# A change to a kernel

A Trainium2 kernel in raw Bass. Each change is traced through the code before it is run; then its result is given, and at the end why.

## The inputs

From the reference program:

~~~python
kernel_name = 'mk_adaln_d1_jaxref_r4_9f3fa3'
~~~

The reference program's inputs, by name, type and shape:

~~~text
L0_attn_x: float32 [1, 4096, 256]
L0_attn_mem: float32 [64, 256]
L0_attn_wq: float32 [256, 256]
L0_attn_wk: float32 [256, 256]
L0_attn_wv: float32 [256, 256]
L0_attn_wo: float32 [256, 256]
L0_attn_w1: float32 [1024, 256]
L0_attn_b1: float32 [1024]
L0_attn_w2: float32 [256, 1024]
L0_attn_b2: float32 [256]
L0_attn_lin1: float32 [256, 256]
L0_attn_lin2: float32 [256, 256]
L0_attn_alpha: float32 []
L0_attn_theta: float32 []
L0_ffn_wg: float32 [64, 256]
L0_ffn_shared_w1: float32 [1536, 256]
L0_ffn_shared_w2: float32 [256, 768]
L0_ffn_expert_w1: float32 [64, 1536, 256]
L0_ffn_expert_w2: float32 [64, 256, 768]
L0_c: float32 [1, 256]
L0_wmod: float32 [256, 1536]
~~~

## The kernel

This version passes the check below. Parts that the changes do not touch are left out, as marked.

~~~python
import math
from contextlib import ExitStack
import concourse.bass as bass
from concourse import mybir
F32 = mybir.dt.float32
F32R = mybir.dt.float32r
BF16 = mybir.dt.bfloat16
I32 = mybir.dt.int32
U32 = mybir.dt.uint32
ALU = mybir.AluOpType
ACT = mybir.ActivationFunctionType
AX = mybir.AxisListType.X
P = 128
D = 256
DC = D // P
HID = 1024
HC = HID // P
# ... lines 18 to 20 left out
TOKENS = 4096
TILES = TOKENS // P
CH = 512
TPC = CH // P
CHUNKS = TOKENS // CH
# ... lines 26 to 28 left out
FFN = 768
FC = FFN // P
CAP = 160
# ... lines 32 to 39 left out
def wait_past(engine, sem, value):
    if isinstance(value, int) and value <= 0:
        return
    engine.wait_ge(sem, value)
# ... lines 44 to 46 left out
def flat(a):
    names = "abcd"[:len(a.shape) - 1]
    return a.rearrange(f"p {' '.join(names)} -> p ({' '.join(names)})")
def mm_split(nc, out, w, x, first, last):
    pairs = ((w[0], x[0]), (w[0], x[1]), (w[1], x[0]))
    for i, (a, b) in enumerate(pairs):
        ins = nc.tensor.matmul(out, a, b, start=first and i == 0, stop=last and i == 2, skip_group_check=True)
    return ins
# ... lines 55 to 79 left out
def shared_buffers(nc, ctx, inner):
    def sb(where, name, shape, dt=F32):
        return where.enter_context(nc.sbuf_tensor(name, shape, dt))
    return {
        "mod": sb(ctx, "mod", [P, 6, D]),
        "ident": sb(ctx, "ident", [P, P]),
        "early": sb(ctx, "early", [P, HC * CH]),
        "last_row": sb(ctx, "last_row", [P, TPC, ROW]),
        "last_index": sb(ctx, "last_index", [P, TPC, TOPK], U32),
        "w1T": [sb(inner, f"w1T_{part}", [P, DC, HID], F32R) for part in ("high", "low")],
        "w2T": [sb(inner, f"w2T_{part}", [P, HC, D], F32R) for part in ("high", "low")],
        "b1c": sb(inner, "b1c", [P, HC]),
        "b2c": sb(inner, "b2c", [P, DC]),
        "pair": [sb(inner, f"pair_{part}", [P, HC, P], F32R) for part in ("high", "low")],
# ... lines 94 to 96 left out
def cut(pair, *at):
    return tuple(t[at] for t in pair)
def memory_stage(nc, T, buf, psum, S):
    with ExitStack() as ctx:
        def sb(name, shape, dt=F32):
            return ctx.enter_context(nc.sbuf_tensor("a_" + name, shape, dt))
        def split(name, shape):
            return sb(name + "_high", shape, F32R), sb(name + "_low", shape, F32R)
        w1T, w2T, mod, ident, b1c, b2c = (buf[k] for k in ("w1T", "w2T", "mod", "ident", "b1c", "b2c"))
        wqk = sb("wqk", [P, 2, DC, D])
        wv = split("wv", [P, DC, D])
        woT = sb("woT", [P, DC, D])
        w2n = split("w2n", [P, DC, HID])
# ... lines 110 to 132 left out
        xms = [split(f"xm{q}", [P, D]) for q in range(4)]
        xT = sb("xT", [P, DC, P])
        xTs = split("xT", [P, DC, P])
        qT = split("qT", [P, DC, P])
        kT = split("kT", [P, DC, 2, P])
# ... lines 138 to 154 left out
        es = [split(f"e{p}", [P, D]) for p in range(2)]
        eT = split("eT", [P, DC, P])
        with ExitStack() as at_first:
            raw = [at_first.enter_context(nc.sbuf_tensor(f"a_raw{i}", [P, HID], F32))[:] for i in range(8)]
        dzs = [split(f"dz{p}", [P, HID]) for p in range(2)]
        hsp = [split(f"h{p}", [P, HID]) for p in range(2)]
# ... lines 161 to 167 left out
        def bank(b, n=CH):
# ... lines 169 to 172 left out
        def mm(out, lhsT, rhs, first, last):
            return nc.tensor.matmul(out, lhsT, rhs, start=first, stop=last, skip_group_check=True)
# ... lines 175 to 190 left out
        def _(sp):
# ... lines 192 to 201 left out
            sp.dma_start(wmod[0], T["wmod"][:, :, 0:CH]).then_inc(S("wmod_in0"), 16)
# ... lines 203 to 208 left out
            for j in (1, 2):
                sp.dma_start(wmod[j], T["wmod"][:, :, j * CH:(j + 1) * CH]).then_inc(S(f"wmod_in{j}"), 16)
# ... lines 211 to 262 left out
            sp.dma_start(first_xT(buf).rearrange("p (t d) -> p t d", t=TPC),
                         T["xT"][0:CH, :].rearrange("(t p) d -> p t d", p=P)).then_inc(S("xT_first"), 16)
# ... lines 265 to 351 left out
        def _(act):
            act.wait_ge(S("cond_in"), 16)
            act.activation(cond_s[:], cond[:], ACT.Sigmoid).then_inc(S("cond_s"), 1)
            def weight_high(name, raw, high):
                act.wait_ge(S(name), 16)
                act.copy(high, raw).then_inc(S("w_high"), 1)
            def turned(n):
# ... lines 359 to 361 left out
                act.copy(flat(xT[:]), bank(6, D)).then_inc(S("xT"), 1)
                wait_past(act, S("z_mm"), 2 * n)
                act.copy(flat(xTs[0][:]), bank(6, D)).then_inc(S("xT_high"), 1)
# ... lines 365 to 369 left out
            def error_high(m, pm):
                act.wait_ge(S("e"), m + 1)
                wait_past(act, S("dW_mm"), 4 * m - 4 - 4 * pm)
                act.copy(es[pm][0][:], e[:]).then_inc(S("e_high"), 1)
                act.wait_ge(S("eT_mm"), m + 1)
                wait_past(act, S("dh_mm"), 2 * m)
                act.copy(flat(eT[0][:]), bank(2, D)).then_inc(S("eT_high"), 1)
                wait_past(act, S("swaT_out"), (m - 1) * 16)
                act.copy(flat(swaT[:]), psum[2][:, D:2 * D]).then_inc(S("swaT"), 1)
            def dz_high(m, pm):
# ... lines 380 to 386 left out
                elif not known(m, 2):
                    act.wait_ge(S("stats"), CHUNKS)
                for g in range(2):
                    act.wait_ge(S("dz"), 2 * m + g + 1)
                    act.copy(dzs[pm][0][:, g * CH:(g + 1) * CH], dz[:, g * CH:(g + 1) * CH])\
# ... lines 392 to 394 left out
            def body(n, q, pairs):
# ... lines 396 to 400 left out
                act.copy(flat(qT[0][:]), bank(0, D))
                act.copy(kT[0][:, :, p, :], psum[0][:, D:2 * D].rearrange("p (c t) -> p c t", c=DC))\
# ... lines 403 to 407 left out
                if known(n, 1):
                    act.wait_ge(S("v_mm"), n + 1)
                    wait_past(act, S("o_mm"), n)
                    act.copy(v[:, p, :], bank(1, D)).then_inc(S("v"), 1)
# ... lines 412 to 414 left out
                act.copy(xms[q][0][:], xm[:]).then_inc(S("xm_high"), 1)
# ... lines 416 to 424 left out
                if not known(n, 1):
                    act.wait_ge(S("v_mm"), n + 1)
                    act.copy(v[:, p, :], bank(1, D)).then_inc(S("v"), 1)
# ... lines 428 to 440 left out
                act.copy(flat(probT[:, 2:4, :, :]), bank(2)).then_inc(S("probT_hi"), 1)
                for g in range(2):
                    act.wait_ge(S("hT_mm"), 2 * n + g + 1)
                    wait_past(act, S("pred_mm"), n)
                    act.copy(flat(hT[0][:, 4 * g:4 * g + 4, :]), bank(3 + g)).then_inc(S("hT_high"), 1)
# ... lines 446 to 455 left out
                act.copy(hsp[p][0][:], h[:]).then_inc(S("h_high"), 1)
# ... lines 457 to 467 left out
                act.copy(swa[:], psum[7][:, D:2 * D]).then_inc(S("swa"), 1)
# ... lines 469 to 475 left out
            act.copy(flat(hT[0][:]), first_xT(buf)).then_inc(S("xT_first_high"), 1)
            dz_high(LAST, 0)
            for j in range(4):
                act.wait_ge(S("dW"), 4 * (LAST - 1) + j + 1)
                k, part = j // 2, slice((j % 2) * CH, (j % 2 + 1) * CH)
                act.copy(w1T[0][:, k, part], dW1T[:, k, part]).then_inc(S("w_high"), 1)
            for g in range(4):
                act.wait_ge(S("w2T_mm"), g + 1)
                act.copy(flat(w2T[0][:, 2 * g:2 * g + 2, :]), bank(W2T_AT[g])).then_inc(S("w_high"), 1)
            act.wait_ge(S("w_high"), 14)
        @block.vector
        def _(dve):
# ... lines 488 to 509 left out
            def deviations(call, chunks):
                cols = slice(chunks[0] * TPC, (chunks[-1] + 1) * TPC)
# ... lines 512 to 537 left out
            def grad_z(m):
# ... lines 539 to 542 left out
                for g in range(2):
                    dve.wait_ge(S("dh_mm"), 2 * m + g + 1)
                    dve.tensor_tensor(dz[:, g * CH:(g + 1) * CH], bank((7, 0)[g]), gp[:, g * CH:(g + 1) * CH],
                                      ALU.mult).then_inc(S("dz"), 1)
            def grad_z_low(m, pm):
                for g in range(2):
                    dve.wait_ge(S("dz_high"), 2 * m + g + 1)
                    c = slice(g * CH, (g + 1) * CH)
                    dve.tensor_tensor(dzs[pm][1][:, c], dz[:, c], dzs[pm][0][:, c].bitcast(F32), ALU.subtract)\
                       .then_inc(S("dz_low"), 1)
            def gather_dW(b, into, banks, js=range(4)):
                for j in js:
                    part = into[:, j // 2, (j % 2) * CH:(j % 2 + 1) * CH]
# ... lines 556 to 561 left out
            def body(n, q, pairs):
# ... lines 563 to 590 left out
                for g in range(2):
# ... lines 592 to 594 left out
                    dve.tensor_tensor(zb[:, g * CH:(g + 1) * CH], bank(5 + g), b1row[:, g * CH:(g + 1) * CH], ALU.add)\
# ... lines 596 to 651 left out
                elif known(n, 3) and not known(n, 4):
                    deviations(1, range(1, CHUNKS))
# ... lines 654 to 679 left out
            def w1_low(j):
                k, part = j // 2, slice((j % 2) * CH, (j % 2 + 1) * CH)
# ... lines 682 to 689 left out
            for b, at in ((b1c, slice(0, HC)), (b2c, slice(HC, HC + DC))):
# ... lines 691 to 695 left out
        def _(pe):
            pe.wait_ge(S("ident"), 1)
            def modulations(js):
                pe.wait_ge(S("cond_w"), 1)
                for j in js:
                    pe.wait_ge(S(f"wmod_in{j}"), 16)
                    for k in range(DC):
                        ins = mm(bank(MOD_BANK[j]), cond_w[:, k, :], wmod[j][:, k, :], k == 0, k == DC - 1)
# ... lines 704 to 720 left out
            def backward(m):
# ... lines 722 to 724 left out
                for g in range(2):
                    for k in range(DC):
                        ins = mm_split(nc, bank((7, 0)[g]), cut(eT, slice(None), k, slice(None)),
                                       cut(w2n, slice(None), k, slice(g * CH, (g + 1) * CH)), k == 0, k == DC - 1)
                    ins.then_inc(S("dh_mm"), 1)
            def gradient_w2(b, tiles, banks):
                pe.wait_ge(S("e_low"), b + len(tiles))
                pe.wait_ge(S("h_low"), b + len(tiles))
                for j in range(4):
                    yield j
                    for t in tiles:
                        ins = mm_split(nc, bank(banks[j]),
                                       cut(es[t], slice(None), slice((j // 2) * P, (j // 2 + 1) * P)),
                                       cut(hsp[t], slice(None), slice((j % 2) * CH, (j % 2 + 1) * CH)),
                                       t == tiles[0], t == tiles[-1])
                    ins.then_inc(S("dW_mm"), 1)
            def gradient_w1(b, tiles, banks):
                pe.wait_ge(S("xm_low"), b - 1 + len(tiles))
                pe.wait_ge(S("dz_low"), 2 * (b - 1 + len(tiles)))
                for j in range(4):
                    yield j
                    for t, at in enumerate(tiles):
                        ins = mm_split(nc, bank(banks[j]),
                                       cut(xms[at], slice(None), slice((j // 2) * P, (j // 2 + 1) * P)),
                                       cut(dzs[t], slice(None), slice((j % 2) * CH, (j % 2 + 1) * CH)),
# ... lines 750 to 763 left out
            def values(n):
# ... lines 765 to 768 left out
                for k in range(DC):
                    ins = mm_split(nc, bank(1, D), cut(xTs, slice(None), k, slice(None)),
                                   cut(wv, slice(None), k, slice(None)), k == 0, k == DC - 1)
                ins.then_inc(S("v_mm"), 1)
            def hidden_layer(n, g, ks):
                for k in ks:
                    ins = mm_split(nc, bank(5 + g), cut(xTs, slice(None), k, slice(None)),
                                   cut(w1T, slice(None), k, slice(g * CH, (g + 1) * CH)), k == 0, k == DC - 1)
                if ks[-1] == DC - 1:
                    ins.then_inc(S("z_mm"), 1)
            def body(n, q, pairs):
# ... lines 780 to 784 left out
                for j in range(4):
                    for k in range(DC):
                        ins = mm(psum[0][:, j * P:(j + 1) * P], wqk[:, j // 2, k, (j % 2) * P:(j % 2 + 1) * P],
# ... lines 788 to 798 left out
                for c in range(DC):
                    for i, (left, right) in enumerate(((0, 0), (0, 1), (1, 0))):
                        for b in range(2):
                            rows = slice(b * DH, (b + 1) * DH)
                            ins = mm(psum[3 + b][:, c * D:(c + 1) * D], qT[left][rows, c, :], kT[right][rows, c, :, :],
# ... lines 804 to 845 left out
                for c in range(DC):
                    for t in range(2):
                        for b in range(2):
                            hd = 2 * c + b
                            ins = mm(psum[5][b * DH:(b + 1) * DH, c * P:(c + 1) * P],
# ... lines 851 to 855 left out
                for k in range(HC):
# ... lines 857 to 860 left out
                    ins = mm_split(nc, bank(7, D), cut(hT, slice(None), k, slice(None)),
                                   cut(w2T, slice(None), k, slice(None)), k == 0, k == HC - 1)
# ... lines 863 to 866 left out
                for k in range(DC):
                    ins = mm(psum[7][:, D:2 * D], oT[:, k, :], woT[:, k, :], k == 0, k == DC - 1)
# ... lines 869 to 871 left out
            def last_w1(at, t, first, last):
                for j in range(4):
                    ins = mm_split(nc, bank(3 + j),
                                   cut(xms[at], slice(None), slice((j // 2) * P, (j // 2 + 1) * P)),
                                   cut(dzs[t], slice(None), slice((j % 2) * CH, (j % 2 + 1) * CH)), first, last)
# ... lines 877 to 904 left out
            for g in range(4):
                for j in (2 * g, 2 * g + 1):
                    ins = mm_split(nc, psum[W2T_AT[g]][:, (j % 2) * D:(j % 2 + 1) * D],
                                   cut(hsp[0], slice(None), slice(j * P, (j + 1) * P)),
                                   cut(es[0], slice(None), slice(None)), False, j % 2 == 1)
                ins.then_inc(S("w2T_mm"), 1)
            pe.wait_ge(S("dz_sum"), LAST + 1)
            pe.wait_ge(S("e_sum"), LAST + 1)
            pe.wait_ge(S("dW"), 4 * (LAST - 1) + 1)
            for j in range(HC):
                mm(psum[3][:, j:j + 1], dz_sum[:, j * P:(j + 1) * P], ones[:, 0:1], True, True)
            for j in range(DC):
                ins = mm(psum[3][:, HC + j:HC + j + 1], e_sum[:, j * P:(j + 1) * P], ones[:, 0:1], True, True)
            ins.then_inc(S("db_mm"), 1)
def token_stage(nc, T, buf, psum, S):
    with ExitStack() as ctx:
        def sb(name, shape, dt=F32):
            return ctx.enter_context(nc.sbuf_tensor("b_" + name, shape, dt))
        def split(name, shape):
            return sb(name + "_high", shape, F32R), sb(name + "_low", shape, F32R)
        w1T, w2T, mod, ident, b1c, b2c = (buf[k] for k in ("w1T", "w2T", "mod", "ident", "b1c", "b2c"))
# ... lines 926 to 932 stand in the diff
        token = sb("token", [P, TPC], I32)
        carry = sb("carry", [P, E])
        xT = sb("xT", [P, TPC, D])
        xTs = [t[:].rearrange("p j n -> p (j n)").rearrange("p (t d) -> p t d", t=TPC) for t in buf["pair"]]
        swaT = sb("swaT", [P, TPC, D])
        hidden = buf["early"][:].rearrange("p (j n) -> p j n", j=HC)
        h2 = split("h2", [P, HC, CH])
        om = sb("om", [P, TPC, D])
        g1 = sb("g1", [P, TPC, D])
        g2 = sb("g2", [P, TPC, D])
        x = sb("x", [P, TPC, D])
        x2 = sb("x2", [P, TPC, D])
        stats = sb("stats", [P, TPC, 6])
        moments = sb("moments", [P, TPC, 2])
        rstd = sb("rstd", [P, TPC])
        half = sb("half", [P, TPC])
        hm = sb("hm", [P, TPC, D])
        hT = sb("hT", [P, DC, CH])
        hTs = split("hT", [P, DC, CH])
# ... lines 952 to 958 left out
        chosen = sb("chosen", [P, TPC, E])
        chosen_b = sb("chosen_b", [P, TPC, E], BF16)
        wsum = sb("wsum", [P, TPC])
        wrec = sb("wrec", [P, TPC])
        rank = sb("rank", [P, TPC, E])
        fits = sb("fits", [P, TPC, E])
        slot = sb("slot", [P, TPC, E])
        slot8 = sb("slot8", [P, TPC, TOPK])
        index = sb("index", [P, TPC, TOPK], U32)
        row = sb("row", [P, TPC, ROW])
        def bank(b, n=CH):
            return psum[b][:, 0:n]
        def mm(out, lhsT, rhs, first, last):
            return nc.tensor.matmul(out, lhsT, rhs, start=first, stop=last, skip_group_check=True)
        def wide(a, n):
            return a.unsqueeze(2).to_broadcast([P, TPC, n])
        def rows_of(a):
            return a.unsqueeze(1).to_broadcast([P, TPC, D])
        def block_of(a, k):
# ... lines 978 to 984 stand in the diff
        for t in (row, buf["last_row"], hT):
# ... lines 986 to 992 stand in the diff
        swaT_tiles = T["swaT"].rearrange("(c t p) d -> p (c t) d", p=P, t=TPC)
        out_rows = T["out"][0:TOKENS, :].rearrange("(c t p) d -> p (c t) d", p=P, t=TPC)
        BANK_Z = range(8)
        BANK_FIRST = [3, 4, 5, 6] + W2T_AT
        BANK_SH = [2, 3, 4, 5, 6, 7, 0, 1, 2, 3, 4, 5]
        BANK_END = [2, 3, 4, 5, 0, 1, 6, 7, 2, 3, 4, 5]
        LIST = 16 * TPC * TOPK
        block = ctx.enter_context(nc.Block())
        @block.sync
        def _(sp):
            def tiles(c):
                return bass.ds(c * TPC, TPC)
            def load_xT(c):
                wait_past(sp, S("xT_low"), c - 1)
                sp.dma_start(xT[:], xT_tiles[:, tiles(c), :]).then_inc(S("xT_in"), 16)
            def load_swaT(c):
                wait_past(sp, S("parts"), c)
                sp.dma_start(swaT[:], swaT_tiles[:, tiles(c), :]).then_inc(S("swaT_in"), 16)
            def load(c):
                wait_past(sp, S("x2"), c)
                sp.dma_start(x[:], x_rows[:, tiles(c), :]).then_inc(S("x_in"), 16)
            def store(c):
                sp.wait_ge(S("base"), 2 * c)
                sp.dma_start(out_rows[:, tiles(c - 1), :], base[:]).then_inc(S("base_out"), 16)
            for cols, raw in s1_raw:
                sp.dma_start(raw, T["s1T"].rearrange("p k n -> p (k n)")[:, cols]).then_inc(S("s1_in"), 16)
            load_swaT(0)
            sp.dma_start(linT[:], T["linT"]).then_inc(S("lin_in"), 16)
# ... lines 1021 to 1028 stand in the diff
            with sp.Fori(1, CHUNKS - 2) as c:
                load_xT(c + 2)
                load_swaT(c + 1)
                store(c)
                load(c + 1)
            load_swaT(CHUNKS - 1)
# ... lines 1035 to 1041 stand in the diff
            sp.wait_ge(S("level0"), 16 * TPC)
            sp.dma_start(first_rows(buf), slot_rows(T, 0)).then_inc(S("x_first"), 16)
            sp.wait_ge(S("base_out"), 16 * (CHUNKS - 1))
            sp.wait_ge(S("w1_first"), 16)
            sp.wait_ge(S("x_first"), 16)
        @block.gpsimd
        def _(pool):
            pool.memset(before[:], 1.0)
            pool.memset(every[:], 1.0)
            pool.memset(carry[:], 0.0).then_inc(S("set"), 1)
            pool.wait_ge(S("set"), 1)
            pool.affine_select(out=before[:], in_=before[:], compare_op=ALU.is_gt, fill=0.0, base=0,
                               pattern=[[1, P]], channel_multiplier=-1)
            pool.iota(slot_base[:], pattern=[[-CAP, E]], base=E * CAP, channel_multiplier=0,
                      allow_small_or_imprecise_dtypes=True)
            pool.iota(token[:], pattern=[[P, TPC]], base=0, channel_multiplier=1).then_inc(S("route_const"), 1)
            def tokens(c, row):
                if not isinstance(c, int) or c > 1:
                    wait_apart(pool, S("row_out"), (c - 1) * LIST, S("passed_pool"))
                pool.tensor_copy(row[:, :, D + E:ROW].bitcast(I32), token[:].unsqueeze(2)).then_inc(S("row_id"), 1)
                wait_apart(pool, S("row_id"), c, S("passed_pool"))
                pool.tensor_scalar(token[:], token[:], float(CH), None, ALU.add).then_inc(S("token"), 1)
# ... lines 1064 to 1073 left out
            with pool.Fori(2, CHUNKS) as c:
                tokens(c, row)
                scatter(c, row, index, range(TOPK), lambda k: S("row_out"))
            tokens(CHUNKS, buf["last_row"])
            scatter(CHUNKS, buf["last_row"], buf["last_index"], range(HELD), lambda k: S(f"level{k}"))
            pool.wait_ge(S("row_out"), (CHUNKS - 1) * LIST)
            for k in range(HELD):
                pool.wait_ge(S(f"level{k}"), 16 * TPC)
        @block.scalar
        def _(act):
            def late(c):
                for g in range(2):
                    act.wait_ge(S("hT_mm"), 2 * c - 1 + g)
                    act.copy(hT[:, :, g * D:(g + 1) * D],
                             bank(g).rearrange("p (k t) -> p k t", k=DC)).then_inc(S("hT"), 1)
                act.wait_ge(S("hT"), 2 * c)
                act.copy(flat(hTs[0][:]), flat(hT[:])).then_inc(S("hT_high"), 1)
                act.wait_ge(S("lg"), c)
                act.activation(gate[:], lg[:], ACT.Exp).then_inc(S("gate_exp"), 1)
            def copy_rows(c, hm, row):
# ... lines 1094 to 1109 stand in the diff
                act.copy(xTs[0][:], xT[:]).then_inc(S("xT_high"), 1)
            def body(c, after, more):
# ... lines 1112 to 1118 stand in the diff
                        act.wait_ge(S("h2"), c * HC + j)
                        wait_past(act, S("om_mm"), 2 * c)
                        act.copy(h2[0][:, j - 1, :], hidden[:, j - 1, :]).then_inc(S("h2_high"), 1)
                if after:
                    late(c)
                if not after:
                    act.wait_ge(S("s1_in"), 16 * len(s1_raw))
                    for cols, raw in s1_raw:
                        act.copy(s1_flat[0][:, cols], raw).then_inc(S("s1_high"), 1)
                if more:
                    x_high(c + 1)
                if after:
                    copy_rows(c, hm, row)
                for g, (dst, banks) in enumerate(((g1, (5, 6)), (g2, (7, 0)))):
                    for m in range(DC):
                        act.wait_ge(S("lin_mm"), c * 4 + 2 * g + m + 1)
                        wait_past(act, S("mT_mm"), 2 * c)
                        if g == 1:
                            wait_past(act, S("base_out"), (c - 1) * 16)
                        act.activation(block_of(dst, m), by_tile(bank(banks[m])), ACT.Sigmoid)\
                           .then_inc(S("gated"), 1)
# ... lines 1140 to 1148 stand in the diff
            body(CHUNKS - 1, True, False)
            late(CHUNKS)
            act.copy(buf["last_row"][:, :, 0:D], hm_last[:]).then_inc(S("row_x"), 1)
            late_shared(CHUNKS, BANK_END)
        @block.vector
        def _(dve):
            def clamps():
                dve.tensor_scalar(mod[:, 4, :], mod[:, 4, :], 1.0, None, ALU.add)
                clamp = hm
                for j, g in enumerate((2, 5)):
                    dve.scalar_tensor_tensor(out=clamp[:, j, :], in0=mod[:, g, :], scalar=-1.0, in1=mod[:, g, :],
                                             op0=ALU.mult, op1=ALU.max).then_inc(S("clamped"), 1)
                    dve.wait_ge(S("clamped"), 3 * j + 1)
                    dve.tensor_scalar(clamp[:, j, :], clamp[:, j, :], 0.25, None, ALU.max)
                    dve.tensor_scalar(mod[:, g, :], mod[:, g, :], 0.0, 2.0, ALU.is_ge, ALU.mult)\
                       .then_inc(S("clamped"), 1)
                    dve.wait_ge(S("clamped"), 3 * j + 2)
                    dve.scalar_tensor_tensor(out=mod[:, g, :], in0=mod[:, g, :], scalar=-1.0, in1=clamp[:, j, :],
                                             op0=ALU.add, op1=ALU.mult).then_inc(S("clamped"), 1)
                dve.wait_ge(S("clamped"), 6)
            dve.wait_ge(S("route_const"), 1)
            def low(out, raw, high):
                return dve.tensor_tensor(out, raw, high.bitcast(F32), ALU.subtract)
            def x_low(c):
                dve.wait_ge(S("xT_high"), c)
                low(xTs[1][:], xT[:], xTs[0][:]).then_inc(S("xT_low"), 1)
            def h2_low(c):
                for g in range(4):
                    dve.wait_ge(S("h2_high"), c * HC + 2 * g + 2)
                    part = slice(2 * g, 2 * g + 2)
                    low(flat(h2[1][:, part, :]), flat(hidden[:, part, :]), flat(h2[0][:, part, :]))\
                        .then_inc(S("h2_low"), 1)
            def route(c, row):
# ... lines 1182 to 1187 left out
                low(flat(hTs[1][:]), flat(hT[:]), flat(hTs[0][:])).then_inc(S("hT_low"), 1)
# ... lines 1189 to 1221 left out
                       .then_inc(S("carry"), 1)
                dve.scalar_tensor_tensor(out=fits[:], in0=rank[:], scalar=float(CAP), in1=chosen[:],
                                         op0=ALU.is_lt, op1=ALU.mult)
                dve.tensor_tensor(slot[:], slot_base[:].unsqueeze(1).to_broadcast([P, TPC, E]), rank[:], ALU.subtract)\
                   .then_inc(S("fits"), 1)
                dve.wait_ge(S("fits"), c)
                dve.tensor_tensor(slot[:], slot[:], fits[:], ALU.mult).then_inc(S("slot"), 1)
                wait_apart(dve, S("slot"), c, S("passed_dve"))
                for t in range(TPC):
                    ins = dve.max(slot8[:, t, :], slot[:, t, :])
                ins.then_inc(S("slot8"), 1)
                dve.wait_ge(S("slot8"), c)
                if index is not buf["last_index"]:
                    wait_past(dve, S("row_out"), (c - 1) * LIST)
                dve.tensor_scalar(index[:], slot8[:], -1.0, float(E * CAP), ALU.mult, ALU.add).then_inc(S("index"), 1)
            def merge(c):
                dve.wait_ge(S("gated"), 4 * c + 2)
                dve.tensor_tensor(g1[:], g1[:], swaT[:], ALU.mult)
                dve.wait_ge(S("gated"), 4 * c + 4)
# ... lines 1241 to 1249 stand in the diff
                    dve.wait_ge(S("sh_mm"), (c - 1) * 2 * FC + 2 * j + 2)
# ... lines 1251 to 1259 stand in the diff
                    dve.wait_ge(S("so_mm"), 2 * c - 1 + g)
                    if not isinstance(c, int) or c < CHUNKS:
                        wait_past(dve, S("base_out"), (c - 1) * 16)
                    dve.tensor_tensor(base[:, 2 * g:2 * g + 2, :], bank(6 + g).rearrange("p (t d) -> p t d", t=2),
                                      mod[:, 5, :].unsqueeze(1).to_broadcast([P, 2, D]), ALU.mult)\
                       .then_inc(S("base_raw"), 1)
                    dve.wait_ge(S("base_raw"), 2 * c - 1 + g)
                    dve.tensor_tensor(base[:, 2 * g:2 * g + 2, :], base[:, 2 * g:2 * g + 2, :],
                                      x2[:, 2 * g:2 * g + 2, :], ALU.add).then_inc(S("base"), 1)
            def residual(c, x2, hm, last):
                dve.wait_ge(S("x_in"), 16 * (c + 1))
                for g in range(2):
                    dve.wait_ge(S("mT_mm"), 2 * c + g + 1)
                    if g == 0 and not last:
                        wait_past(dve, S("base"), 2 * c)
                    dve.tensor_tensor(x2[:, 2 * g:2 * g + 2, :], bank(2 + g).rearrange("p (t d) -> p t d", t=2),
                                      mod[:, 2, :].unsqueeze(1).to_broadcast([P, 2, D]), ALU.mult)\
                       .then_inc(S("x2_raw"), 1)
                dve.wait_ge(S("x2_raw"), 2 * c + 2)
# ... lines 1279 to 1295 left out
                ins.then_inc(S("hn"), 1)
                dve.wait_ge(S("hn"), c + 1)
                dve.tensor_tensor(hm[:], hm[:], rows_of(mod[:, 4, :]), ALU.mult).then_inc(S("hscaled"), 1)
                dve.wait_ge(S("hscaled"), c + 1)
                dve.tensor_tensor(hm[:], hm[:], rows_of(mod[:, 3, :]), ALU.add).then_inc(S("hm"), 1)
            def body(c, after, more):
                h2_low(c)
                if after:
                    route(c, row)
                for m in range(DC):
                    dve.wait_ge(S("om_mm"), 2 * c + m + 1)
                    wait_past(dve, S("parts"), c)
                    dve.tensor_scalar(block_of(om, m), by_tile(bank(3 + m)), b2c[:, m:m + 1], None, ALU.add)\
                       .then_inc(S("om"), 1)
                if after:
                    slots_of(c, index)
                if after and more:
                    shared(c, BANK_SH)
                elif not after:
                    for i, (cols, raw) in enumerate(s1_raw):
# ... lines 1316 to 1324 stand in the diff
                    if after:
                        base_rows(c, c + 1, x2)
                    residual(c, x2, hm, False)
                else:
                    residual(c, x2_last, hm_last, True)
                    shared(c, BANK_SH)
            for g in range(4):
                low(flat(w2T[1][:, 2 * g:2 * g + 2, :]), bank(W2T_AT[g]), flat(w2T[0][:, 2 * g:2 * g + 2, :]))\
                    .then_inc(S("w2T_low"), 1)
            clamps()
            body(0, False, True)
            body(1, True, True)
            with dve.Fori(2, CHUNKS - 1) as c:
                body(c, True, True)
            body(CHUNKS - 1, True, False)
            route(CHUNKS, buf["last_row"])
            base_rows(CHUNKS - 1, CHUNKS, x2)
            slots_of(CHUNKS, buf["last_index"])
            shared(CHUNKS, BANK_END)
            base_rows(CHUNKS, CHUNKS, x2_last, last_base(buf))
        @block.tensor
        def _(pe):
# ... lines 1347 to 1355 left out
            def gates(c):
                pe.wait_ge(S("hT"), 2 * c)
                for t in range(TPC):
                    for k in range(DC):
                        ins = mm(psum[2][:, t * E:(t + 1) * E], hT[:, k, t * P:(t + 1) * P], wgT[:, k, :],
                                 k == 0, k == DC - 1)
                ins.then_inc(S("gate_mm"), 1)
            def ranks(c):
                pe.wait_ge(S("chosen"), c)
                flat = chosen_b[:].rearrange("p t e -> p (t e)")
                mm(psum[1][:, 0:TPC * E], every[:], flat, True, True)
                mm(psum[1][:, D:D + TPC * E], before[:], flat, True, True).then_inc(S("rank_mm"), 1)
            def shared_up(c, banks, step):
                for i in range(2 * FC):
                    j, part = i // 2, i % 2
                    step(i)
                    if i >= 8:
                        pe.wait_ge(S("gT"), (c - 1) * FC + (i - 8) // 2 + 1)
                    col = (FC + j if part == 0 else j) * P
                    for k in range(DC):
# ... lines 1376 to 1390 stand in the diff
                pe.wait_ge(S("hT_low"), c)
            def amid(c, i):
                if i == 0:
                    routed(c)
                if i == 1:
                    pe.wait_ge(S("om"), 2 * c + 2)
                if i in (3, 4, 5, 6):
                    pe.wait_ge(S("gated"), 4 * c + i - 2)
                if i == 7:
                    pe.wait_ge(S("carry"), c * TPC)
            def after_merge(c, i):
                amid(c, i)
                if i < 2:
                    pe.wait_ge(S("x2_raw"), 2 * c + i + 1)
            def at_end(c, i):
                if i == 0:
                    routed(c)
                if i == 5:
                    pe.wait_ge(S("carry"), c * TPC)
                if i == 6:
                    pe.wait_ge(S("base_raw"), 2 * c - 2)
            def gate_of_attention(c, m):
                for k in range(DC):
                    ins = mm(bank(5 + m), linT[:, 0, k, m * P:(m + 1) * P], block_of(swaT, k), k == 0, k == DC - 1)
                ins.then_inc(S("lin_mm"), 1)
            def body(c, after, last=False):
                if after:
                    pe.wait_ge(S("xT_low"), c)
                for j in range(HC):
                    if not after and j >= 4:
# ... lines 1421 to 1423 left out
                    if j == 6 and after:
                        wait_past(pe, S("base_raw"), 2 * c - 2)
                    for k in range(DC):
                        ins = mm_split(nc, bank((BANK_Z if after else BANK_FIRST)[j]), cut(w1T, slice(None), k, slice(j * P, (j + 1) * P)),
                                       [block_of(a, k) for a in xTs], k == 0, k == DC - 1)
                    ins.then_inc(S("z_mm"), 1)
                if not after:
                    pe.wait_ge(S("lin_in"), 16)
                pe.wait_ge(S("swaT_in"), 16 * (c + 1))
                pe.wait_ge(S("h2"), c * HC + 6)
                gate_of_attention(c, 0)
                if after:
                    turn_rows(c, hm)
                pe.wait_ge(S("h2"), c * HC + 7)
                gate_of_attention(c, 1)
                if after:
                    gates(c)
                pe.wait_ge(S("h2"), c * HC + 5)
                for m in range(DC):
                    for k in range(HC):
                        if m == 0 and k % 2 == 0:
                            pe.wait_ge(S("h2_low"), c * 4 + k // 2 + 1)
                        ins = mm_split(nc, bank(3 + m), cut(w2T, slice(None), k, slice(m * P, (m + 1) * P)),
                                       cut(h2, slice(None), k, slice(None)), k == 0, k == HC - 1)
                    ins.then_inc(S("om_mm"), 1)
                if after:
                    ranks(c)
                for k in range(DC):
                    pe.wait_ge(S("om"), 2 * c + k + 1)
                    for m in range(DC):
                        ins = mm(bank((7, 0)[m]), linT[:, 1, k, m * P:(m + 1) * P], block_of(om, k), k == 0, k == DC - 1)
                        if k == DC - 1:
# ... lines 1456 to 1462 stand in the diff
                for g in range(2):
                    for b in range(4):
                        t, k = 2 * g + b // 2, b % 2
                        ins = turn(psum[2 + g][:, b * P:(b + 1) * P], g1[:, t, k * P:(k + 1) * P])
                    ins.then_inc(S("mT_mm"), 1)
                if last:
                    shared_up(c, BANK_SH, lambda i: after_merge(c, i))
# ... lines 1470 to 1476 stand in the diff
            body(CHUNKS - 1, True, last=True)
            pe.wait_ge(S("gT"), (CHUNKS - 2) * FC + 4)
# ... lines 1479 to 1488 stand in the diff
    return buf["early"][:, DC * 2 * FFN:DC * 2 * FFN + TPC * D].rearrange("p (t d) -> p t d", t=TPC)
def slot_rows(T, n):
    return T["slots"][bass.ds(n * CAP, CAP), :].rearrange("(h p) d -> p h d", h=2)
def scatter_rows(pool, T, row, index, ks, last_slot, done):
    for k in ks:
        for t in range(TPC):
            pool.indirect_dma_start(
                out=T["slots"], out_offset=bass.IndirectOffsetOnAxis(ap=index[:, t, k:k + 1], axis=0),
                in_=row[:, t, :], in_offset=None, bounds_check=last_slot, oob_is_err=False).then_inc(done(k), 16)
def expert_stage(nc, T, buf, psum, S):
    with ExitStack() as ctx:
        def sb(name, shape, dt=F32):
            return ctx.enter_context(nc.sbuf_tensor("c_" + name, shape, dt))
        mod, ident = buf["mod"], buf["ident"]
        w1 = [buf["early"][:, 0:DC * 2 * FFN].rearrange("p (k f) -> p k f", k=DC), sb("w1_1", [P, DC, 2 * FFN])]
        w2 = [sb(f"w2_{p}", [P, FC, D]) for p in range(2)]
        x = [first_rows(buf)] + [sb(f"x{q}", [HALF, 2, ROW])[:] for q in range(1, 4)]
        xT = [sb(f"xT{p}", [P, DC, CAP]) for p in range(2)]
        sil = sb("sil", [P, FC, CAP])
        gT = [sb(f"gT{p}", [P, FC, CAP]) for p in range(2)]
        yT = sb("yT", [P, DC, CAP])
        y = sb("y", [HALF, 2, D])
        H = FC // 2
        Y_BANK = (5, 7)
        def mm(out, lhsT, rhs, first, last):
            return nc.tensor.matmul(out, lhsT, rhs, start=first, stop=last, skip_group_check=True)
# ... lines 1515 to 1548 left out
        def _(act):
            def y_cols(n):
                for m in range(DC):
                    act.wait_ge(S("y_mm"), n + 1)
                    wait_past(act, S("yR_mm"), n)
                    ins = act.copy(yT[:, m, :], psum[Y_BANK[m]][:, 0:CAP])
                ins.then_inc(S("yT"), 1)
            def step(n, q, rows_in, weights_in):
# ... lines 1557 to 1559 left out
                act.copy(flat(xT[p][:]), psum[0][:, 0:DC * CAP]).then_inc(S("xT"), 1)
                if not isinstance(n, int) or n >= 1:
                    y_cols(n - 1)
                for g in range(2):
                    act.wait_ge(S("h_mm"), 4 * n + 2 * g + 1)
                    wait_past(act, S("gT"), 2 * n - 1 + g)
                    act.activation(flat(sil[:, g * H:(g + 1) * H, :]), psum[1 + 2 * g][:, 0:H * CAP], ACT.Silu)\
                       .then_inc(S("sil"), 1)
# ... lines 1568 to 1570 left out
        def _(dve):
# ... lines 1572 to 1579 left out
            def step(n, q, rows_in, weights_in):
                p = q % 2
                for g in range(2):
                    dve.wait_ge(S("sil"), 2 * n + g + 1)
                    dve.wait_ge(S("h_mm"), 4 * n + 2 * g + 2)
                    wait_past(dve, S("y_mm"), n - 1)
                    dve.tensor_tensor(flat(gT[p][:, g * H:(g + 1) * H, :]), psum[2 + 2 * g][:, 0:H * CAP],
                                      flat(sil[:, g * H:(g + 1) * H, :]), ALU.mult).then_inc(S("gT"), 1)
# ... lines 1588 to 1610 left out
        def _(pe):
# ... lines 1612 to 1619 left out
            def up(n, p, weights_in):
                wait_past(pe, S(f"w1_in{p}"), (weights_in - (1 - p)) * 16)
                pe.wait_ge(S("xT"), n + 1)
                for g in range(2):
                    for part in range(2):
                        wait_past(pe, S("sil" if part == 0 else "gT"), 2 * n - 1 + g)
                        for j in range(H):
                            col = ((FC if part == 0 else 0) + g * H + j) * P
                            for k in range(DC):
                                ins = mm(psum[1 + 2 * g + part][:, j * CAP:(j + 1) * CAP], w1[p][:, k, col:col + P],
                                         xT[p][:, k, :], k == 0, k == DC - 1)
                        ins.then_inc(S("h_mm"), 1)
            def down(n, p, weights_in):
                pe.wait_ge(S(f"w2_in{p}"), weights_in * 16)
                wait_past(pe, S("yT"), n)
                for g in range(2):
                    pe.wait_ge(S("gT"), 2 * n + g + 1)
                    for m in range(DC):
                        for k in range(g * H, (g + 1) * H):
                            ins = mm(psum[Y_BANK[m]][:, 0:CAP], w2[p][:, k, m * P:(m + 1) * P], gT[p][:, k, :],
                                     k == 0, k == FC - 1)
# ... lines 1641 to 1661 left out
def build(nc, T):
# ... lines 1663 to 1666 left out
    with ExitStack() as ctx:
        psum = [ctx.enter_context(nc.psum_tensor(f"bank{b}", [P, CH], F32)) for b in range(8)]
# ... lines 1669 to 1673 left out
def kernel(**inputs):
# ... lines 1675 to 1678 left out
    def split(w):
        k, n = w.shape
        return np.ascontiguousarray(w.reshape(k // P, P, n).transpose(1, 0, 2))
    w = {k[len("L0_"):]: v for k, v in a.items()}
    e1, e2 = w["ffn_expert_w1"], w["ffn_expert_w2"]
    arrays = {
        "x": w["attn_x"].reshape(TOKENS, D),
        "mem": w["attn_mem"],
        "wqkT": np.ascontiguousarray(np.stack([split(w["attn_wq"].T), split(w["attn_wk"].T)], axis=1)),
        "wvT": split(w["attn_wv"].T),
        "woT": split(w["attn_wo"].T),
        "w1T": split(w["attn_w1"].T),
        "w2T": split(w["attn_w2"].T),
        "w2n": split(w["attn_w2"]),
# ... lines 1693 to 1698 left out
        "linT": np.ascontiguousarray(np.stack([split(w["attn_lin1"].T), split(w["attn_lin2"].T)], axis=1)),
        "wgT": split(w["ffn_wg"].T),
        "s1T": split(w["ffn_shared_w1"].T),
        "s2T": split(w["ffn_shared_w2"].T),
        "e1T": np.ascontiguousarray(e1.reshape(E, 2 * FFN, DC, P).transpose(0, 3, 2, 1)),
        "e2T": np.ascontiguousarray(e2.reshape(E, D, FC, P).transpose(0, 3, 2, 1)),
        "c": np.ascontiguousarray(w["c"].reshape(DC, P).T),
        "wmod": split(w["wmod"]),
    }
    nc = bacc.Bacc("TRN2", target_bir_lowering=False, num_devices=1)
    T = {k: nc.dram_tensor("in_" + k, v.shape, mybir.dt.from_np(v.dtype), kind="ExternalInput").ap()
         for k, v in arrays.items()}
# ... lines 1711 to 1717 left out
~~~

## The check

Each version is built for the chip and then run in the instruction-level simulator with its race detector on. The run must end, and the outputs must be finite and agree with the reference within bounds. A version can fail by a data race, a semaphore race, a deadlock, NaN or inf, wrong values, a read of memory that it has not written, or a refusal by the build. The simulator fills memory that was never written with NaN and refuses most reads of bytes that still belong to an earlier tile. The race detector takes semaphore waits and drains, with what follows from them, as order. Queue order serves between TensorE's matmuls and transposes, except in the row-tile case below; on another engine it does not order a compute instruction's write after an earlier compute instruction's read, whatever the distance. It also counts as data races, when nothing orders them, two engines on one PSUM bank and 32-partition quadrant, reads included; two matmuls from different row tiles of one tiling mode into one bank and quadrant; and two Pool instructions in which different Q7 cores both read or both write the same 16 partitions, the cores being counted from each operand's start partition. A wait on an engine's compute instruction covers its earlier compute instructions. Most reads of SBUF or PSUM bytes last written under another tensor's name are refused, padding included.

## Change 1, to the kernel above

~~~diff
--- before.py
+++ after.py
@@ -926,7 +926,8 @@
         linT = sb("linT", [P, 2, DC, D])
         wgT = sb("wgT", [P, DC, E])
         s1T = split("s1T", [P, DC, 2 * FFN])
-        s2T = split("s2T", [P, FC, D])
+        s2T = sb("s2T", [P, FC, D])
+        gT = sb("gT", [P, FC, CH])
         before = sb("before", [P, P], BF16)
         every = sb("every", [P, P], BF16)
         slot_base = sb("slot_base", [P, E])
@@ -978,7 +979,7 @@
             return a[:, :, k * P:(k + 1) * P]
         def by_tile(a):
             return a.rearrange("p (t n) -> p t n", t=TPC)
-        gT, sil, gTs = hidden, [hidden[:, FC + p, :] for p in range(2)], h2
+        sil = [hidden[:, FC + p, :] for p in range(2)]
         x2_last, hm_last = xT, swaT
         s1_flat = [flat(t[:]) for t in s1T]
         s1_raw, at = [], 0
@@ -986,7 +987,6 @@
             n = min(math.prod(t.shape[1:]), DC * 2 * FFN - at)
             s1_raw.append((slice(at, at + n), flat(t[:])[:, 0:n]))
             at += n
-        s2_raw = hidden[:, 0:FC // 2, :].rearrange("p j n -> p (j n)")
         base = g2
         x_rows = T["x"].rearrange("(c t p) d -> p (c t) d", p=P, t=TPC)
         xT_tiles = T["xT"].rearrange("(c t p) d -> p (c t) d", p=P, t=TPC)
@@ -1021,8 +1021,7 @@
             sp.dma_start(wgT[:], T["wgT"]).then_inc(S("wg_in"), 16)
             load(0)
             load_xT(1)
-            sp.wait_ge(S("h2_low"), 4)
-            sp.dma_start(s2_raw, T["s2T"].rearrange("p k n -> p (k n)")).then_inc(S("s2_in"), 16)
+            sp.dma_start(s2T[:], T["s2T"]).then_inc(S("s2_in"), 16)
             load_xT(2)
             load_swaT(1)
             load(1)
@@ -1035,7 +1034,7 @@
             store(CHUNKS - 2)
             load(CHUNKS - 1)
             store(CHUNKS - 1)
-            sp.wait_ge(S("gT_low"), CHUNKS * FC)
+            sp.wait_ge(S("h2_low"), 4 * CHUNKS)
             sp.dma_start(buf["early"][:, 0:DC * 2 * FFN], T["e1T"][0].rearrange("p k f -> p (k f)"))\
               .then_inc(S("w1_first"), 16)
             sp.wait_ge(S("row_out"), (CHUNKS - 1) * LIST)
@@ -1094,16 +1093,10 @@
                 wait_past(act, S("row_out"), (c - 1) * LIST)
                 act.copy(row[:, :, 0:D], hm[:]).then_inc(S("row_x"), 1)
             def late_shared(c, banks):
-                def high(j):
-                    act.wait_ge(S("gT"), (c - 1) * FC + j + 1)
-                    act.copy(gTs[0][:, j, :], gT[:, j, :]).then_inc(S("gT_high"), 1)
                 for j in range(FC):
                     act.wait_ge(S("sh_mm"), (c - 1) * 2 * FC + 2 * j + 1)
                     wait_past(act, S("gT"), (c - 1) * FC + max(j - 1, 0))
                     act.activation(sil[j % 2], bank(banks[2 * j]), ACT.Silu).then_inc(S("sil"), 1)
-                    if j > 0:
-                        high(j - 1)
-                high(FC - 1)
             def x_high(c):
                 act.wait_ge(S("xT_in"), 16 * c)
                 wait_past(act, S("z_mm"), c * HC)
@@ -1112,7 +1105,8 @@
                 for j in range(HC + 1):
                     if j < HC:
                         act.wait_ge(S("z_mm"), c * HC + j + 1)
-                        wait_past(act, S("so_mm"), 2 * (c - 1))
+                        if j >= FC:
+                            wait_past(act, S("gT"), FC * (c - 1))
                         act.activation(hidden[:, j, :], bank((BANK_Z if after else BANK_FIRST)[j]), ACT.Silu, bias=b1c[:, j:j + 1])\
                            .then_inc(S("h2"), 1)
                     if j > 0:
@@ -1140,9 +1134,6 @@
                 if after:
                     late_shared(c, BANK_SH)
             body(0, False, True)
-            act.wait_ge(S("s2_in"), 16)
-            act.copy(flat(s2T[0][:]), s2_raw).then_inc(S("s2_high"), 1)
-            act.wait_ge(S("s2_low"), 1)
             body(1, True, True)
             with act.Fori(2, CHUNKS - 1) as c:
                 body(c, True, True)
@@ -1241,9 +1232,6 @@
                 dve.tensor_tensor(g2[:], g2[:], om[:], ALU.mult).then_inc(S("parts"), 1)
                 dve.wait_ge(S("parts"), c + 1)
                 dve.tensor_tensor(g1[:], g1[:], g2[:], ALU.add).then_inc(S("merged"), 1)
-            def gT_low(c, j):
-                dve.wait_ge(S("gT_high"), (c - 1) * FC + j + 1)
-                low(gTs[1][:, j, :], gT[:, j, :], gTs[0][:, j, :]).then_inc(S("gT_low"), 1)
             def shared(c, banks):
                 for j in range(FC):
                     dve.wait_ge(S("sil"), (c - 1) * FC + j + 1)
@@ -1251,9 +1239,6 @@
                     wait_past(dve, S("so_mm"), (c - 1) * 2)
                     dve.tensor_tensor(gT[:, j, :], bank(banks[2 * j + 1]), sil[j % 2], ALU.mult)\
                        .then_inc(S("gT"), 1)
-                    if j > 0:
-                        gT_low(c, j - 1)
-                gT_low(c, FC - 1)
             def base_rows(c, merges, x2, base=base):
                 dve.wait_ge(S("merged"), merges)
                 for g in range(2):
@@ -1316,9 +1301,6 @@
                         dve.wait_ge(S("s1_high"), i + 1)
                         low(s1_flat[1][:, cols], raw, s1_flat[0][:, cols]).then_inc(S("s1_low"), 1)
                 merge(c)
-                if not after:
-                    dve.wait_ge(S("s2_high"), 1)
-                    low(flat(s2T[1][:]), s2_raw, flat(s2T[0][:])).then_inc(S("s2_low"), 1)
                 if more:
                     x_low(c + 1)
                 if more:
@@ -1376,15 +1358,14 @@
                         ins = mm_split(nc, bank(banks[i]), cut(s1T, slice(None), k, slice(col, col + P)),
                                        cut(hTs, slice(None), k, slice(None)), k == 0, k == DC - 1)
                     ins.then_inc(S("sh_mm"), 1)
-            def shared_down(c):
+            def shared_down(c, ready):
                 for g in range(2):
                     for t in range(2):
                         for k in range(FC):
                             if g == 0 and t == 0:
-                                pe.wait_ge(S("gT_low"), (c - 1) * FC + max(k, 2) + 1)
-                            ins = mm_split(nc, psum[6 + g][:, t * D:(t + 1) * D],
-                                           cut(gTs, slice(None), k, slice((2 * g + t) * P, (2 * g + t + 1) * P)),
-                                           cut(s2T, slice(None), k, slice(None)), k == 0, k == FC - 1)
+                                pe.wait_ge(S("gT"), (c - 1) * FC + max(k + 1, ready))
+                            ins = mm(psum[6 + g][:, t * D:(t + 1) * D], gT[:, k, (2 * g + t) * P:(2 * g + t + 1) * P],
+                                     s2T[:, k, :], k == 0, k == FC - 1)
                     ins.then_inc(S("so_mm"), 1)
             def routed(c):
                 pe.wait_ge(S("lg"), c)
@@ -1456,7 +1437,7 @@
                             ins.then_inc(S("lin_mm"), 1)
                 if after and not last:
                     shared_up(c, BANK_SH, lambda i: amid(c, i))
-                    shared_down(c)
+                    shared_down(c, 3)
                 if last:
                     pe.wait_ge(S("lg"), c)
                 pe.wait_ge(S("merged"), c + 1)
@@ -1470,7 +1451,7 @@
             body(0, False)
             pe.wait_ge(S("wg_in"), 16)
             pe.wait_ge(S("s1_low"), len(s1_raw))
-            pe.wait_ge(S("s2_low"), 1)
+            pe.wait_ge(S("s2_in"), 16)
             body(1, True)
             with pe.Fori(2, CHUNKS - 1) as c:
                 body(c, True)
@@ -1479,10 +1460,10 @@
             turn_rows(CHUNKS, hm_last)
             pe.wait_ge(S("gT"), (CHUNKS - 2) * FC + 5)
             gates(CHUNKS)
-            shared_down(CHUNKS - 1)
+            shared_down(CHUNKS - 1, 3)
             ranks(CHUNKS)
             shared_up(CHUNKS, BANK_END, lambda i: at_end(CHUNKS, i))
-            shared_down(CHUNKS)
+            shared_down(CHUNKS, 4)
 def first_rows(buf):
     return flat(buf["mod"][0:HALF, 0:3, :])[:, 0:2 * ROW].rearrange("p (h d) -> p h d", h=2)
 def last_base(buf):
~~~

### Trace

1. The diff, in order.
- `s2T` becomes one F32 tile; new F32 tile `gT` [P, 6, 512]; the aliases `gT = hidden`, `gTs = h2` and `s2_raw` go. `sil` stays on `hidden[:, 6]` and `hidden[:, 7]`.
- SP: `s2T` is loaded directly, without `h2_low >= 4`. The e1T load into `early` waits `h2_low >= 4*CHUNKS` instead of `gT_low`.
- ACT: `high(j)` goes. The `hidden` write waits `gT >= FC*(c-1)` only for `j >= FC`, instead of `so_mm`. The s2 copy and the `s2_low` wait go.
- DVE: `gT_low` and the s2 low part go.
- PE: `shared_down(c, ready)` uses plain `mm` after `gT`; `s2_in` replaces `s2_low`; `ready` is 3, 3, then 4.

2. Space. Old `s2T` was 12,288 bytes per partition. New `s2T` plus `gT` is 6,144 + 12,288 = 18,432, a growth of 6,144. The large visible tiles are: mod 6,144, ident 512, early 16,384, w1T and w2T 32,768, pair 8,192, linT 4,096, s1T 24,576, s2T and gT 18,432, xT and swaT 8,192, h2 32,768, om/g1/g2/x/x2 20,480, hm 4,096, hT and hTs 12,288. That is 188,928 bytes. `row` and `last_row` add over 4 KB each, and the routing tiles a few KB. The result is near 200 to 206 KB against roughly 212,992 usable. ROW, E and some declarations are left out, so the total is not exact, but several KB appear spare.

3. Operands. `mm(psum[6+g][:, t*D:...], gT[:, k, 128 cols], s2T[:, k, :])` has K=128, M=128, N=256, both F32 in SBUF, output half a bank. The t=1 group starts after the t=0 group is complete; its start flag clears bits and not data, as the Trainium skill's PSUM page says. The sums survive. Legal, and more exact than the split.

4. First use of `s2T`. The SP DMA adds 16 to `s2_in`, and PE waits 16 before `body(1)`. The first read is `shared_down(1)`. Nothing writes it later. The removed SP wait stood before `load_xT(2)` and the loads after it; these have their own waits (`xT_low >= 1`, `parts >= 1`, `x2 >= 1`).

5. Does PE read `gT` too early? In g=0, t=0 the waits are `(c-1)*6 + max(k+1, 3)`: for c=1 these are 3,3,3,4,5,6. Slice k needs k+1. Later t and g come after the wait for 6. For c=8: 46,46,46,46,47,48. Each is covered.

6. Does DVE overwrite `gT` while PE reads it? `wait_past(dve, S("so_mm"), (c-1)*2)` stands in `shared`. For c=2 it asks 2, which `shared_down(1)` gives; for c=8 it asks 14, given by `shared_down(7)`, which PE issues before `shared_up(8)`. It is ordered and has no cycle.

7. PSUM banks under `ready`. With BANK_SH, bank 6 holds i=4 (silu j=2) and bank 7 i=5 (product j=2). `gT` at 3 implies both reads, since the product waits on `sil`. Banks 6 and 7 are free. With BANK_END they hold i=6 and i=7 (j=3), so 4 is needed, and `ready` is 4. The old `gT_low` value 3 came after product j=3 because it lagged one step; the new number replaces that lag. In the last phase, `turn_rows` waits +4 and `gates` +5 as before.

8. `hidden[:, 0..5]` writes in ACT `body(c)` now wait only for `z_mm`. Can DVE still be reading them in `h2_low(c-1)`? PE in `body(c-1)` waits `h2_low >= (c-1)*4 + 4` before the om matmuls end, and issues z of chunk c later. `z_mm >= c*8+1` therefore follows all four low parts. ACT's own `h2_high` reads follow too, because `h2_low` waits for `h2_high`. For c=1, 4 and 7 the chain is the same. The reads are complete.

9. `hidden[:, 6..7]` also carry `sil`. Entering `body(c)`, calls 1..c-1 of `shared` are due, giving 6(c-1): c=2 waits 6, c=7 waits 36. The products read `sil`, so this covers WAR, and the earlier silu writes through `sil`. For c=0 and c=1 no `sil` use precedes. `shared(6)` on DVE needs nothing from ACT `body(7)`, so waiting 36 does not block.

10. `late_shared(c)` writes `sil[0]` when `h2_low(c)` may read `hidden[:, 6]`? ACT waits `sh_mm >= (c-1)*12+1`; PE issues that after the om matmuls which waited for `h2_low` up to `c*4+4`. ACT's copy of the same slice is ahead of that low part. For j=2..5 the wait `(c-1)*6+j-1` includes product j-2, the reader of that half. Closed for j=0 and 1 by `sh_mm`.

11. `h2` no longer serves as `gTs`. Its next write waits `om_mm >= 2*c` before `h2_high`, and `h2_low` follows `h2_high`. The om matmuls, which wait for `h2_low`, and DVE's `h2_low` itself are its only visible readers.

12. e1T into `early[:, 0:3072]`, that is `hidden[:, 0..5]`. `h2_low` reaches 4*8=32 with chunk 7, after ACT's writes and copies. `gT` no longer lives there and nothing writes these slices again. The loaded range stops at column 3072, where `sil` and `last_base` begin. Final `base_rows` writes columns 3072..4095 after `so_mm >= 15`, which PE reaches after `gT >= 48`; the last `sil` reads are over.

13. Other orders the removed ACT waits might have carried. `late(1)` overwrites `hT`, which was s1 raw: PE waited `s1_low` before `body(1)`, and ACT waits on `hT_mm` from that body. `row` in `copy_rows(1)` has the same PE link through `z_mm`. g1 and g2 in `body(c)` follow `mT_mm >= 2*c`, hence `merged`. Pool's scatter preamble is left out; no visible Pool line uses a removed name.

14. End of queue. ACT `late_shared(7)` needs `sh_mm` and `gT`; DVE gives them in `shared(7)` after `residual`. ACT then runs `late(8)`, PE passes `gates(8)` and `shared_down(7)`, DVE passes `route(8)` and `base_rows(7)`, then `shared(8)`. No printed wait asks for `gT_low`, `gT_high`, `s2_high` or `s2_low`. No cycle appears.

15. Weighing. No fault was found. The riskiest new access is ACT's unguarded write of `hidden[:, 0..5]`, closed by PE's `pe.wait_ge(S("h2_low"), c * 4 + k // 2 + 1)` ahead of the next `z_mm`. What remains open is the exact space total and the omitted lines. The forecast is a pass.

Verdict before the run: it passes the check (chance of passing: 88 in 100).

### Result

The version passed the check. It also gave the right result on a Trainium2 chip.

## Why change 1 passed

A near version failed with a data race:

~~~text
PsumBankConflict: PSUM bank conflict (core 0): PE WRITE(bank6) and the earlier Activation READ(bank6) both use PSUM bank 6, partitions 0-31, and nothing orders them: the earlier instruction is Activation instruction #1065 and engine PE is only synchronized with Activation instructions through #1064.
Prior Instruction I-4478 : ACT Activation wait:S[b_gT]>=44 out=[dt.float32@early_set+3584:[[4096, 128], [1, 512]]] in=[dt.float32@bank6_set:[[512, 128], [1, 512]], 0, 1, 0] func=ActivationFunctionType.Silu  update:S[b_sil]++1
[cut]
~~~

From that version to this one:

~~~diff
--- before.py
+++ after.py
@@ -1359,10 +1359,10 @@
                                        cut(hTs, slice(None), k, slice(None)), k == 0, k == DC - 1)
                     ins.then_inc(S("sh_mm"), 1)
-            def shared_down(c):
+            def shared_down(c, ready):
                 for g in range(2):
                     for t in range(2):
                         for k in range(FC):
                             if g == 0 and t == 0:
-                                pe.wait_ge(S("gT"), (c - 1) * FC + max(k, 2) + 1)
+                                pe.wait_ge(S("gT"), (c - 1) * FC + max(k + 1, ready))
                             ins = mm(psum[6 + g][:, t * D:(t + 1) * D], gT[:, k, (2 * g + t) * P:(2 * g + t + 1) * P],
                                      s2T[:, k, :], k == 0, k == FC - 1)
@@ -1438,5 +1438,5 @@
                 if after and not last:
                     shared_up(c, BANK_SH, lambda i: amid(c, i))
-                    shared_down(c)
+                    shared_down(c, 3)
                 if last:
                     pe.wait_ge(S("lg"), c)
@@ -1461,8 +1461,8 @@
             pe.wait_ge(S("gT"), (CHUNKS - 2) * FC + 5)
             gates(CHUNKS)
-            shared_down(CHUNKS - 1)
+            shared_down(CHUNKS - 1, 3)
             ranks(CHUNKS)
             shared_up(CHUNKS, BANK_END, lambda i: at_end(CHUNKS, i))
-            shared_down(CHUNKS)
+            shared_down(CHUNKS, 4)
 def first_rows(buf):
     return flat(buf["mod"][0:HALF, 0:3, :])[:, 0:2 * ROW].rearrange("p (h d) -> p h d", h=2)
~~~

The most fragile place is bank 6 in the final `shared_down(CHUNKS, 4)`. `BANK_END` gives index 6 to bank 6, so `late_shared(8)` reads it at j=3, under the wait 42+2=44. That is the instruction in the message: `wait:S[b_gT]>=44`, input bank 6, output `early` at 3584, which is `sil[1]`.

In the near version PE's first wait is 42+max(0,2)+1=45. It covers products 0 to 2 and, through their `sil` waits, Silu 0 to 2. Silu j=3 stays unordered, and PE writes bank 6.

Here `max(k + 1, ready)` with `ready` 4 asks for 46. Product j=3 first waits `sil >= 46`, so both its own read of bank 7 and Silu's read of bank 6 are over.

The two other calls use `BANK_SH`, where banks 6 and 7 belong to j=2, so 3 is enough. In the passing kernel the same number 3 stood on `gT_low`, and `gT_low(c, j - 1)` was issued after product j; its third increment therefore followed product j=3.

The rule is in the message and in the Trainium skill's PSUM page: two engines on one bank and 32-partition quadrant must be ordered, reads included.

The trace in hindsight. The forecast was right. Step 7 decided it: "They hold i=6 and i=7 (j=3), so 4 is needed", together with the remark that the old value 3 lagged one step. The near version's message confirms the first; the second follows from the old code, which issued `gT_low(c, j - 1)` after product j. One detail of step 14 is false: DVE's `shared(7)` gives only `gT`, while `sh_mm` comes from PE's `shared_up`. The absence of a cycle does not depend on it. Step 15 named the `hidden[:, 0..5]` write as the riskiest access, while the near version broke at the bank handover of step 7; both were closed by correct lines. Step 2 could not total the space because of left-out declarations, and the successful build settles it. Step 13 leaned partly on left-out lines for Pool, and the simulator pass reports no race there.

To carry over. When a wait moves from a later semaphore to an earlier one in the same chain, recompute its count for each call's bank list, checking that every engine's last read of the reused PSUM bank is covered.
